# A change to a kernel

A Trainium2 kernel in raw Bass. Each change is traced through the code before it is run; then its result is given, and at the end why.

## The inputs

From the reference program:

~~~python
kernel_name = 'mk_flamingo_gated_d4_seqx_r8_b4f111'
~~~

The reference program's inputs, by name, type and shape:

~~~text
x: float32 [16, 128, 128]
ctx_1024: float32 [16, 128, 128]
mask_BxS2_bk0: bool [16, 128]
mask_Bx1xSxS2_ik1: int32 [16, 1, 128, 128]
mask_Bx1x1xS2_ik0: int32 [16, 1, 1, 128]
g_xattn: float32 [4]
g_ffn: float32 [4]
L0_xattn_ln_x_g: float32 [128]
L0_xattn_ln_x_b: float32 [128]
L0_xattn_ln_l_g: float32 [128]
L0_xattn_ln_l_b: float32 [128]
L0_xattn_q_gamma: float32 [64]
L0_xattn_k_gamma: float32 [64]
L0_xattn_W_q: float32 [128, 128]
L0_xattn_W_kv: float32 [128, 256]
L0_xattn_W_out: float32 [128, 128]
L0_xattn_b_out: float32 [128]
L0_ffn_gate_weight: float32 [16, 128]
L0_ffn_expert_up: float32 [16, 128, 64]
L0_ffn_expert_down: float32 [16, 64, 128]
L0_ffn_shared_up: float32 [128, 256]
L0_ffn_shared_down: float32 [256, 128]
L1_xattn_Wq: float32 [128, 1024]
L1_xattn_Wk: float32 [128, 1024]
L1_xattn_Wv: float32 [128, 1024]
L1_xattn_Wo: float32 [1024, 128]
L1_xattn_bo: float32 [128]
L1_ffn_W_fc: float32 [512, 128]
L1_ffn_b_fc: float32 [512]
L1_ffn_A_fc: float32 [16, 128]
L1_ffn_B_fc: float32 [512, 16]
L1_ffn_W_proj: float32 [128, 512]
L1_ffn_b_proj: float32 [128]
L1_ffn_A_proj: float32 [16, 512]
L1_ffn_B_proj: float32 [128, 16]
L2_xattn_Wq: float32 [128, 128]
L2_xattn_bq: float32 [128]
L2_xattn_Wk: float32 [128, 128]
L2_xattn_bk: float32 [128]
L2_xattn_Wv: float32 [128, 128]
L2_xattn_bv: float32 [128]
L2_xattn_Wo: float32 [128, 128]
L2_xattn_bo: float32 [128]
L2_ffn_gate_w: float32 [8, 128]
L2_ffn_expert_w: float32 [8, 128, 128]
L2_ffn_expert_b: float32 [8, 128]
L2_ffn_combine_w: float32 [128, 128]
L3_xattn_wq: float32 [128, 128]
L3_xattn_bq: float32 [128]
L3_xattn_wk: float32 [128, 128]
L3_xattn_bk: float32 [128]
L3_xattn_wv: float32 [128, 128]
L3_xattn_bv: float32 [128]
L3_xattn_wo: float32 [128, 128]
L3_xattn_bo: float32 [128]
L3_ffn_gate_weight: float32 [32, 128]
L3_ffn_e_score_correction_bias: float32 [32]
L3_ffn_experts_gate_up: float32 [32, 128, 128]
L3_ffn_experts_down: float32 [32, 128, 64]
L3_ffn_shared_gate_w: float32 [128, 128]
L3_ffn_shared_up_w: float32 [128, 128]
L3_ffn_shared_down_w: float32 [128, 128]
~~~

## The kernel

This version passes the check below. Parts that the changes do not touch are left out, as marked.

~~~python
import concourse.bass as bass
from concourse import mybir
from contextlib import ExitStack
F32 = mybir.dt.float32
BF16 = mybir.dt.bfloat16
I32 = mybir.dt.int32
U8 = mybir.dt.uint8
ALU = mybir.AluOpType
ACT = mybir.ActivationFunctionType
AX = mybir.AxisListType
P = 128
NB = 16
T = NB * P
GB = 4
NG = NB // GB
GT = GB * P
# ... lines 17 to 23 left out
C_EB = C_BFC + 4
NCOL = C_EB + 8
R_G, R_BV2, R_BV3, R_SB = 0, 8, 8 + P, 8 + 2 * P
# ... lines 27 to 31 left out
class Kernel:
    def __init__(self, nc, ctx, dram, out):
        self.nc, self.ctx, self.dram, self.out = nc, ctx, dram, out
        self.psum = ctx.enter_context(nc.psum_tensor("psum", [P, 8, 512], F32))
        self.bank = [self.psum[:, i, :] for i in range(8)]
        sb = self.sb
        self.x = sb("x", [P, T])
        self.xnt = sb("xnt", [P, T])
        self.ctx_tok = sb("ctx_tok", [P, T])
        self.ctxt = sb("ctxt", [P, T])
        self.big = [sb(f"big{i}", [P, T]) for i in range(3)]
        self.negb = sb("negb", [P, T])
        self.mask16 = self.negb[:, 0:T // 2].bitcast(BF16)
        self.ident = sb("ident", [P, P])
        self.headmask8 = sb("headmask8", [P, 16])
        self.headmask4 = sb("headmask4", [P, 4])
        self.ones8 = sb("ones8", [P, 4, 32])
        self.ident16 = sb("ident16", [P, P], BF16)
        self.gated_bo = sb("gated_bo", [P, 5, P])
        self.pick8 = sb("pick8", [P, 8])
        self.pick = sb("pick", [P, 8, P], BF16)
        self.mask3i = sb("mask3i", [P, 2 * P], I32)
        self.mask3f = sb("mask3f", [P, 2, 2 * P])
        self.mask3p = sb("mask3p", [P, 3, 2 * P], BF16)
        self.mask3 = sb("mask3", [P, 2 * P], BF16)
        self.cols = sb("cols", [P, NCOL])
        self.rows = sb("rows", [P, NROW])
        self.gate = sb("gate", [P, 8])
        self.minus_half = sb("minus_half", [P, NB])
        self.mv = sb("mv", [P, NB * 2])
        self.rstd = sb("rstd", [P, 5 * NB])
        self.mask0 = sb("mask0", [1, T], U8)
        self.floor = sb("floor", [P, 1])
        self.mask2 = sb("mask2", [P, T], I32)
        self.w = {}
        self.sels = sb("sels", [P, 2048], BF16)
        self.combt = sb("combt", [P, T], BF16)
        self.chosen = self.mask2[0:32, :].bitcast(F32)
        self.own = []
        self.work = sb("work", [P, 13 * 1024])
    def sb(self, name, shape, dt=F32):
        return self.ctx.enter_context(self.nc.sbuf_tensor(name, shape, dt))
# ... lines 74 to 113 left out
    def turn_full_mask(self, sp, set_up, turned):
        sp.wait_ge(set_up, 1)
        for g, to in enumerate(self.turned_masks()[1:], 1):
            at = 32 * g
            sp.dma_start(to[0:P - at, :], self.mask16[at:, :]).then_inc(turned, 16)
            sp.dma_start(to[P - at:, :], self.mask16[0:at, :]).then_inc(turned, 16)
    def full_mask_rows(self, b, g):
        mask = self.turned_masks()[g]
        for r in range(4):
            of, to = slice(32 * r, 32 * r + 32), (r + g) % 4
# ... lines 124 to 147 left out
class Stage:
    def __init__(self, tensor, scalar, vector, gpsimd, sync, ready, added=None, over=None):
        self.tensor, self.scalar, self.vector, self.gpsimd, self.sync = tensor, scalar, vector, gpsimd, sync
        self.ready, self.added, self.over = ready, added, over
# ... lines 152 to 160 left out
class Arena:
    def __init__(self, k, at=0):
        self.k, self.at = k, at
    def take(self, words, pattern=None, **sizes):
        a = self.k.work[:, self.at:self.at + words]
        self.at += words
        assert self.at <= 13 * 1024, self.at
        return a.rearrange(pattern, **sizes) if pattern else a
# ... lines 169 to 187 left out
def load_weights(k, sp, layers):
    for s in layers:
        for dst, src in weights_of_layer(k, s):
            sp.dma_start(dst, src).then_inc(k.late[s], 16)
def place_weights(k):
# ... lines 193 to 198 left out
    k.loaded = {n: k.sem(n + "_loaded") for n in ("x", "second_x", "ctx", "second_ctx", "first", "mask", "xt", "ctxt", "rows")}
def first_loads(k, sp):
    d, half = k.dram, T // 2
    sp.dma_start(k.cols[:, :], d["cols"]).then_inc(k.loaded["first"], 16)
    for n in ("wq0", "wkv0"):
        sp.dma_start(k.w[n][:, :], d[n]).then_inc(k.loaded["first"], 16)
    sp.dma_start(k.x[:, 0:half], d["x"][:, 0:half]).then_inc(k.loaded["x"], 16)
    sp.dma_start(k.x[:, half:T], d["x"][:, half:T]).then_inc(k.loaded["second_x"], 16)
    sp.dma_start(k.mask0[:, :], d["mask0"]).then_inc(k.loaded["mask"], 16)
    sp.dma_start(k.ctx_tok[:, 0:half], d["ctx"][:, 0:half]).then_inc(k.loaded["ctx"], 16)
    sp.dma_start(k.ctx_tok[:, half:T], d["ctx"][:, half:T]).then_inc(k.loaded["second_ctx"], 16)
    sp.dma_start(k.xnt[:, :], d["xt"]).then_inc(k.loaded["xt"], 16)
    sp.dma_start(k.ctxt[:, :], d["ctxt"]).then_inc(k.loaded["ctxt"], 16)
    sp.dma_start(k.rows[:, :], d["rows"]).then_inc(k.loaded["rows"], 16)
    sp.dma_start(k.w["wo0"][:, :], d["wo0"]).then_inc(k.loaded["rows"], 16)
# ... lines 214 to 230 left out
class NormalisedTail:
    def __init__(self, k, a, S, out, per):
        self.k, self.S, self.out, self.per = k, S, out, per
        self.xn = a.take(2 * P * per, "p (n c) -> p n c", n=2)
        self.mv = k.mv[:, :].rearrange("p (b two) -> p b two", two=2)
        self.var, self.r, self.t, self.nr, self.nm = (k.rstd[:, n * NB:(n + 1) * NB] for n in range(5))
        self.links = 0
# ... lines 238 to 241 left out
    def root(self, pool, n):
        S, of = self.S, slice(n * self.per, (n + 1) * self.per)
# ... lines 244 to 252 left out
        pool.tensor_tensor(nm, self.mv[:, of, 0], nr, ALU.mult).then_inc(S["root"], 1)
    def scale(self, act, n):
        S = self.S
# ... lines 256 to 263 left out
    def turn(self, pe, n):
        S = self.S
        pe.wait_ge(S["normed"], n + 1)
        if n:
            pe.wait_ge(S["kept"], n)
# ... lines 269 to 272 left out
    def keep(self, act, n):
        S, w = self.S, self.per * P
        act.wait_ge(S["turned"], n + 1)
        act.activation(self.k.xnt[:, n * w:(n + 1) * w], self.out(n)[:, 0:w], ACT.Copy)\
           .then_inc(S["kept"], 1)
def latent_attention(k):
    nc, bank, psum = k.nc, k.bank, k.psum
# ... lines 280 to 298 left out
    S = {n: k.sem("a0_" + n) for n in
         ("ident", "made", "mask", "gained", "centred", "set", "stats", "rooted", "gates", "fixed", "proj", "put", "sq",
          "sum", "rms", "key", "turn", "tq", "score", "max", "shift", "exp", "inv", "pturn", "pt", "pv", "o", "out",
          "half", "added", "stated", "xb", "sel", "chain", "root", "normed", "turned", "kept")}
    after = NormalisedTail(k, a, S, lambda n: bank[6] if n < 6 else bank[4], 2)
# ... lines 304 to 316 left out
    def tensor(pe):
# ... lines 318 to 325 left out
        def project(n):
            of = slice(n * P, (n + 1) * P)
# ... lines 328 to 339 left out
            pe.matmul(bank[2][:, 0:256], k.ctxt[:, of], other_w, start=True, stop=True).then_inc(S["proj"], 1)
# ... lines 341 to 361 left out
        def turn_weights(n):
# ... lines 363 to 365 left out
            if n >= 6 and n % 2 == 0:
                pe.wait_ge(S["kept"], (n - 6) // 2 + 1)
            elif n == NB - 1:
                pe.wait_ge(S["kept"], 6)
# ... lines 370 to 413 left out
    def scalar(act):
        def weights():
            act.wait_ge(k.loaded["first"], 48)
            act.wait_ge(S["ident"], 6)
            for at, w, gain in ((0, wkv[:, P:2 * P], "ln_l_g"), (P, wq[:, :], "ln_l_g"), (2 * P, wkv[:, 0:P], "ln_l_g"),
                                (3 * P, wkv[:, :], "ln_x_g")):
                act.activation(gained[:, at:at + w.shape[1]], w, ACT.Copy, scale=k.col(gain)).then_inc(S["gained"], 1)
# ... lines 421 to 424 left out
            act.activation(own_w, bank[0][:, 0:384], ACT.Copy).then_inc(S["set"], 1)
            act.activation(other_w, bank[1][:, 0:256], ACT.Copy).then_inc(S["set"], 1)
            act.wait_ge(S["centred"], 2)
            act.activation(own_b, bank[2][:, 0:384], ACT.Copy).then_inc(S["set"], 1)
            act.activation(other_b, bank[3][:, 0:256], ACT.Copy).then_inc(S["set"], 1)
# ... lines 430 to 444 left out
        def keep_weights(n):
# ... lines 446 to 448 left out
            act.activation(probt[:, n % 2, :], bank[6][:, :], ACT.Copy).then_inc(S["pt"], 1)
        def keep_turned(n):
# ... lines 451 to 456 left out
            act.activation(kt[:, n % 2, :], bank[3][:, P:3 * P], ACT.Copy).then_inc(S["tq"], 1)
        def keep_gathered(n):
# ... lines 459 to 461 left out
            act.activation(ot[:, n % 2, :], bank[7][:, 0:P], ACT.Copy).then_inc(S["o"], 1)
# ... lines 463 to 469 left out
        act.wait_ge(k.loaded["rows"], 32)
        act.activation(k.gate[:, :], k.rows[:, R_G:R_G + 8], ACT.Tanh).then_inc(S["gates"], 1)
# ... lines 472 to 492 left out
    def vector(dve):
# ... lines 494 to 498 left out
        def masks():
# ... lines 500 to 506 left out
            dve.tensor_copy(k.pick[:, :, :], k.pick8[:, :].unsqueeze(2).broadcast_to([P, 8, P])).then_inc(S["made"], 1)
# ... lines 508 to 528 left out
        def gated():
            dve.wait_ge(k.loaded["rows"], 32)
# ... lines 531 to 596 left out
    def gpsimd(pool):
# ... lines 598 to 602 left out
        def norms(p):
            of = slice(12 * p, 12 * p + 12)
# ... lines 605 to 640 left out
    def ready(eng, g):
        eng.wait_ge(S["kept"], 2 * g + 2)
    return Stage(tensor, scalar, vector, gpsimd, sync, ready)
def small_head_attention(k, prev, tag, sub, names, bias_q, bias_k, bv, bo, mask_rows, set_mask, weights_of, selectors,
                         turn_mask=None):
    nc, bank, psum = k.nc, k.bank, k.psum
# ... lines 647 to 662 left out
    S = {n: k.sem(f"{tag}_" + n) for n in
         (*(("rotated",) if turn_mask else ()), "setup", "stepped", "zero", "proj", "k", "q", "v", "km", "vp", "score", "max", "sub", "exp", "turn", "pt", "pv",
          "ones", "kept_pv", "token", "inv", "on", "back", "ot", "out", "added", "stated", "xb", "sel", "chain", "root", "normed", "turned", "kept")}
    after = NormalisedTail(k, a, S, lambda n: bank[4], 2)
# ... lines 667 to 675 left out
        at = 144 * g - 16 * (g % 2) + 32 * i
        return vp[:, b % 2, at:at + 32]
    by_token = bank[7][:, 256:512]
    def tensor(pe):
# ... lines 680 to 692 left out
        def score(b):
            c, q = b % 2, qt[:, (b // GB) % 2, (b % GB) * P:(b % GB + 1) * P]
            for half in range(2):
                if b:
                    pe.wait_ge(S["sub"], 2 * b - 1 + half)
# ... lines 698 to 712 left out
        def turn(b, g):
# ... lines 714 to 716 left out
            if g == 0 and b >= 7 and b % 2 == 1:
                pe.wait_ge(S["kept"], (b - 7) // 2 + 1)
# ... lines 719 to 771 left out
        for b in range(NB + 1):
            if 0 < b < NB:
                score(b)
            if b:
# ... lines 776 to 778 left out
                if at := fills(b):
                    if b >= 3:
                        pe.wait_ge(S["on"], b - 2)
                    elif b == 1:
                        prev.ready(pe, NG - 1)
# ... lines 784 to 808 left out
    def gpsimd(pool):
        xv = k.x[:, :].rearrange("p (b c) -> p b c", b=NB)
        def keys(b):
# ... lines 812 to 816 left out
            pool.tensor_tensor(km[:, b % 2, :, :], kb.unsqueeze(1).broadcast_to([P, 4, P]),
                               k.headmask4[:, :].unsqueeze(2).broadcast_to([P, 4, P]),
# ... lines 819 to 825 left out
        for b in range(NB + 1):
# ... lines 827 to 834 left out
                src = vr[:, (m // GB) % 2, (m % GB) * P:(m % GB + 1) * P]
                pool.tensor_tensor(slots(vp[:, m % 2, :], 0),
                                   src.rearrange("p (g i c) -> p g i c", g=4, i=4),
                                   bv.rearrange("p (g i c) -> p g i c", g=4, i=4),
                                   ALU.add).then_inc(S["vp"], 1)
            if b >= 5 and (b - 5) % 2 == 0 and b < 13:
                selector_piece(pool, k, *selectors, S["sel"], (b - 5) // 2)
            if b < NG:
                xg = xv[:, b * GB:(b + 1) * GB, :]
                pool.tensor_tensor(xg, xg, bo.unsqueeze(1).broadcast_to([P, GB, P]), ALU.add)\
                    .then_inc(S["xb"], 1)
            if b >= 5 and b % 2 == 1:
                after.root(pool, (b - 5) // 2)
        after.root(pool, NB // 2 - 2)
        yield
        after.root(pool, NB // 2 - 1)
    def scalar(act):
        def evict(g, which, src):
# ... lines 853 to 857 left out
            else:
                act.activation(vr[:, g % 2, :], src[:, :], ACT.Copy).then_inc(S["v"], 1)
# ... lines 860 to 863 left out
        def exponential(b, half):
            act.wait_ge(S["sub"], 2 * b + half + 1)
            p = prob[:, b % 2, half * 1024:(half + 1) * 1024]
            act.activation(p, p, ACT.Exp).then_inc(S["exp"], 1)
        def keep_gathered(b):
# ... lines 869 to 871 left out
            act.activation(gathered[:, b % 2, :], bank[6][:, 0:256], ACT.Copy).then_inc(S["kept_pv"], 1)
        def keep_back(b):
# ... lines 874 to 876 left out
            act.activation(ot[:, b % 2, :], bank[6][:, 256:256 + P], ACT.Copy).then_inc(S["ot"], 1)
        for b in range(NB):
# ... lines 879 to 884 left out
            for g in range(4):
                act.wait_ge(S["turn"], 4 * b + g + 1)
                act.activation(probt[:, g, :], bank[4 + g % 2][:, :], ACT.Copy).then_inc(S["pt"], 1)
# ... lines 888 to 904 left out
    def vector(dve):
        gate = k.gate[:, sub:sub + 1]
# ... lines 907 to 930 left out
        for b in range(NB):
# ... lines 932 to 938 left out
            for half in range(2):
                s = psum[:, 2 * half:2 * half + 2, :].rearrange("p n (i c) -> p (n i) c", i=4)
                dve.wait_ge(S["max"], 2 * b + half + 1)
                dve.tensor_tensor(prob[:, b % 2, half * 1024:(half + 1) * 1024]
                                  .rearrange("p (h c) -> p h c", c=P), s,
                                  nmax[:, b % 2, 8 * half:8 * half + 8].unsqueeze(2)
                                  .broadcast_to([P, 8, P]), ALU.add).then_inc(S["sub"], 1)
# ... lines 946 to 955 left out
    def ready(eng, g):
        eng.wait_ge(S["kept"], 2 * g + 2)
# ... lines 958 to 963 left out
def wide_attention(k, prev, tag, out_t, loads):
    nc, bank, psum, sub = k.nc, k.bank, k.psum, 2
# ... lines 966 to 977 left out
    S = {n: k.sem(f"{tag}_" + n) for n in
         ("xb", "fill", "fillv", "kq", "v", "score", "max", "sub", "exp", "sum", "inv", "norm", "turn",
          "pt", "pv", "ot", "out", "read", "stated", "chain", "root", "normed", "turned", "kept")}
    after = NormalisedTail(k, a, S, lambda n: bank[7], 1)
    U = 2 * NB
# ... lines 983 to 990 left out
    def sync(sp):
        prev.over(sp)
        sp.wait_ge(k.late[2], k.late_count[2])
        for dst, src in loads:
            sp.dma_start(dst[:, :], src).then_inc(k.late[3], 16)
# ... lines 996 to 998 left out
    def tensor(pe):
# ... lines 1000 to 1010 left out
        def score(u, half):
            if u:
                pe.wait_ge(S["sub"], 2 * u - 1 + half)
# ... lines 1014 to 1016 left out
            for c in range(4):
                for r in range(2):
                    rows, at = slice(64 * r, 64 * r + 64), half * 512 + c * P
# ... lines 1020 to 1068 left out
        for u in range(U + 2):
            ahead = u + 1 < U
# ... lines 1071 to 1104 left out
            if u < U:
# ... lines 1106 to 1109 left out
                if u >= NB + 4:
                    pe.wait_ge(S["kept"], u - NB - 3)
# ... lines 1112 to 1143 left out
    def scalar(act):
        def evict(u, n, src):
            act.wait_ge(S["fill"], 4 * u + n + 1)
            at = slice((n % 2) * 512, (n % 2) * 512 + 512)
            if n < 2:
                act.activation(kt[:, u % 2, at], src[:, :], ACT.Copy).then_inc(S["kq"], 1)
            else:
                act.activation(qt[:, u % 2, at], src[:, :], ACT.Copy, scale=0.125).then_inc(S["kq"], 1)
        def exponential(u, half):
            act.wait_ge(S["sub"], 2 * u + half + 1)
            p = prob[:, u % 2, 8 * half:8 * half + 8, :]
            act.activation(p, p, ACT.Exp).then_inc(S["exp"], 1)
        def keep_turned(u, t):
            act.wait_ge(S["turn"], 4 * u + t + 1)
            act.activation(probt[:, t, :], bank[4 + t % 2][:, :], ACT.Copy).then_inc(S["pt"], 1)
# ... lines 1159 to 1165 left out
        for u in range(U + 1):
            ahead, behind = u + 1 < U, u >= 1
# ... lines 1168 to 1192 left out
            if u < U:
                for j, src in enumerate((bank[7], bank[4])):
                    act.wait_ge(S["fillv"], 2 * u + j + 1)
                    act.activation(v[:, u % 2, j * 512:(j + 1) * 512], src[:, :], ACT.Copy)\
# ... lines 1197 to 1204 left out
    def vector(dve):
        def maximum(u, half):
# ... lines 1207 to 1213 left out
            dve.tensor_tensor(prob[:, u % 2, h, :], s,
                              nmax[:, u % 2, h].unsqueeze(2).broadcast_to([P, 8, P]), ALU.add)\
               .then_inc(S["sub"], 1)
# ... lines 1217 to 1222 left out
        def finish(u):
# ... lines 1224 to 1233 left out
            dve.scalar_tensor_tensor(out=xb, in0=bank[6][:, 0:P], scalar=k.gate[:, sub:sub + 1], in1=xb,
# ... lines 1235 to 1250 left out
    def ready(eng, g):
        eng.wait_ge(S["kept"], GB * (g + 1))
    return Stage(tensor, scalar, vector, gpsimd, sync, ready)
def selector_piece(pool, k, experts, width, sem, piece):
    s = k.sels[:, 0:experts * width].rearrange("p (e c) -> p e c", c=width)
    if piece == 0:
        pool.memset(k.sels[:, 0:experts * width], 0.0).then_inc(sem, 1)
        return
# ... lines 1259 to 1270 stand in the diff
            return a.take(words * n, "p (t e) -> p t e", t=words)
        self.st = a.take(GT)
        self.s, self.w, self.low = take(E), take(E), take(E)
        self.base = take(E) if rbias is not None else self.s
        self.v = take(E + 8 - top)
        self.rep = take(E + 8 - top)
        if groups:
            spare = 8 - top_groups if groups >= 8 else 0
            self.gsc, self.grep = take(groups + spare), take(groups + spare)
            self.gmask = take(groups)
            self.tmp = [take(groups) for _ in range(4)]
        self.tot, self.best = a.take(NB), take(8)
# ... lines 1283 to 1288 stand in the diff
            if prev:
                prev.ready(pe, g)
            pe.matmul(k.bank[self.at][32 * g:32 * g + 32, :], self.gate_w[:, :], k.xnt[:, g * GT:(g + 1) * GT],
                      start=True, stop=True).then_inc(S["logit"], 1)
    def turn(self, pe):
        k, S = self.k, self.S
# ... lines 1295 to 1298 left out
    def turn_back(self, pe, n):
        k, S, rows = self.k, self.S, 3 * self.E
        g, whole = self.turns[n]
# ... lines 1302 to 1304 left out
        for c in range(GB):
            if whole:
                mm = pe.transpose(k.bank[7][0:self.E, c * P:(c + 1) * P], self.w[:, GB * g + c, :], k.ident[:, :])
                continue
            mm = pe.matmul(k.bank[7][0:rows, c * P:(c + 1) * P],
# ... lines 1310 to 1312 left out
    def scores(self, act):
        k, S = self.k, self.S
        act.wait_ge(S["logit"], NG)
        act.activation(self.st, k.bank[self.at][:, :], ACT.Sigmoid if self.kind == "sigmoid" else ACT.Copy)\
           .then_inc(S["st"], 1)
    def exponential(self, act):
        act.wait_ge(self.S["shift"], 1)
        act.activation(self.w, self.s, ACT.Exp).then_inc(self.S["exp"], 1)
    def keep(self, act, n):
        k, S, rows = self.k, self.S, 3 * self.E
# ... lines 1323 to 1329 stand in the diff
           .then_inc(S["comb"], 1)
    def choose(self, dve):
        k, S, E, G, best = self.k, self.S, self.E, self.G, self.best
        s, v, w, low, tot, base, rep, parts = (self.s, self.v, self.w, self.low, self.tot, self.base, self.rep,
                                               self.parts)
        done = [0]
# ... lines 1336 to 1339 left out
        def wide(x, n):
            return x.unsqueeze(2).broadcast_to([P, NB, n])
# ... lines 1342 to 1360 left out
        if self.top < 8:
            dve.memset(v[:, :, E:], self.NONE)
# ... lines 1363 to 1365 left out
        for c in range(GB):
            ins = dve.tensor_copy(s[:, c::GB, :], k.bank[5][:, c * P:(c + 1) * P]
                                  .rearrange("p (g e) -> p g e", e=32)[:, :, 0:E])
        link(ins)
        if self.kind == "softmax":
            link(dve.tensor_reduce(tot, s, AX.X, ALU.max))
            link(dve.tensor_tensor(s, s, wide(tot, E), ALU.subtract))
# ... lines 1373 to 1376 left out
            link(dve.tensor_tensor(v[:, :, 0:E], w, wide(tot, E), ALU.mult))
            mark(rep, v, E, self.top)
            link(dve.scalar_tensor_tensor(out=w, in0=rep[:, :, 0:E], scalar=self.MARK, in1=v[:, :, 0:E],
                                          op0=ALU.is_equal, op1=ALU.mult))
        else:
            gs = E // G
            if self.rbias is not None:
                link(dve.tensor_tensor(base, s, self.rbias.unsqueeze(1).broadcast_to([P, NB, E]), ALU.add))
            q = base.rearrange("p t (g s) -> p t g s", s=gs)
            if G >= 8:
                link(dve.tensor_reduce(self.gsc[:, :, 0:G], q, AX.X, ALU.max))
                mark(self.grep, self.gsc, G, self.top_groups)
                link(dve.tensor_scalar(self.gmask, self.grep[:, :, 0:G], self.MARK, None, ALU.is_equal))
            else:
# ... lines 1391 to 1400 left out
                ranked(self.gsc, self.gmask, self.top_groups, hi1, hi2)
            for b in range(0, NB, 4):
                ins = dve.tensor_tensor(v[:, b:b + 4, 0:E].rearrange("p t (g s) -> p t g s", s=gs),
                                        q[:, b:b + 4], self.gmask[:, b:b + 4, :].unsqueeze(3)
                                        .broadcast_to([P, 4, G, gs]), ALU.mult)
            link(ins)
            mark(rep, v, E, self.top)
            link(dve.scalar_tensor_tensor(out=w, in0=rep[:, :, 0:E], scalar=self.MARK, in1=s,
# ... lines 1409 to 1412 left out
            link(dve.tensor_scalar(tot, tot, self.factor, None, ALU.mult))
            link(dve.tensor_tensor(w, w, wide(tot, E), ALU.mult))
# ... lines 1415 to 1418 left out
def feed_forward(k, prev, tag, sub, tiles, function, ahead, lags, one_down=False, routing=None, spare=(), bias=None,
                 requantise=None, joint=False, on_act=False, head=None):
    nc, bank = k.nc, k.bank
    J = len(tiles)
    N = NG * J
    LAG = 4 if one_down else 2
    ROOT, NORM, TURN = lags
    routed = routing is not None
    second = tiles[0][2] is not None
    last_sub = sub == 7
    a = Arena(k)
# ... lines 1430 to 1439 stand in the diff
        tail = Arena(k, TAIL_AT)
        xn = tail.take(2 * GT, "p (n c) -> p n c", n=2)
        bn, mv = tail.take(6 * GB, "p (b c) -> p b c", b=GB), tail.take(2 * NB, "p (b c) -> p b c", b=NB)
        var, rstd, t, minus, shift = (tail.take(NB) for _ in range(5))
    q = requantise(k, a, bank[3]) if requantise else None
    R = ahead + 3
    ring = [one[:, n * GT:(n + 1) * GT] for one in spare for n in range(NG)][:R]
    ring += [a.take(GT) for _ in range(R - len(ring))]
    assert last_sub or a.at <= TAIL_AT, a.at
    names = ["up", "act", "down", "added"]
    names += ["up2", "second", "prod"] if second else []
    names += ["sel", "made"] if routed else []
    names += ["summed"] if one_down else []
    names += ["biased"] if bias is not None else []
    names += ["stored"] if last_sub else ["stated", "aggr", "chain", "rstd", "normed", "turned", "kept"]
    S = {n: k.sem(f"{tag}_" + n) for n in names}
    weighted = [t[3] is not None for t in tiles]
    W = sum(weighted)
    def made(n):
        return n // J * W + sum(weighted[:n % J + 1])
    weighted_tiles = [n for n in range(N) if weighted[n % J]]
    up_banks = (bank[0], bank[1], bank[3]) if one_down else (bank[0], bank[1])
# ... lines 1462 to 1465 left out
    DOWNS = NG * (J // 2 if one_down else J)
    def wait_ready(eng, n):
        eng.wait_ge(S["prod"] if second else S["act"], n + 1)
    def wait_free(eng, n):
        if n >= R:
            if weighted[(n - R) % J]:
# ... lines 1472 to 1474 left out
    def last(g):
        return (g + 1) * J - 1 + LAG
    def tail_at(m, late):
        for g in range(NG):
            if m == (last(NG - 2) + late + g if joint and late and g < NG - 1 else last(g) + late):
                return g
        return None
    roots = [(0, NG - 1), (NG - 1, NG)] if joint else [(g, g + 1) for g in range(NG)]
    def tensor(pe):
        def up(n):
            g, j = divmod(n, J)
            tokens = slice(g * GT, (g + 1) * GT)
            if prev and j == 0:
                prev.ready(pe, g)
            if n >= B:
                pe.wait_ge(S["act"], n - B + 1)
            pe.matmul(up_banks[n % B][:, :], tiles[j][0], k.xnt[:, tokens], start=True, stop=True)\
              .then_inc(S["up"], 1)
            if second:
                if n >= 2:
                    pe.wait_ge(S["second"], n - 1)
                pe.matmul(bank[2 + n % 2][:, :], tiles[j][2], k.xnt[:, tokens], start=True, stop=True)\
                  .then_inc(S["up2"], 1)
        def select(n):
            g, j = divmod(n, J)
            if n in selected:
                c = selected.index(n)
                pe.wait_ge(r.S["comb"], r.turns.index((g, False)) + 1)
                if c >= 2:
                    pe.wait_ge(S["made"], made(selected[c - 2]))
                pe.matmul(bank[4 + c % 2][:, :], tiles[j][3], k.combt[:, g * GT:(g + 1) * GT],
                          start=True, stop=True).then_inc(S["sel"], 1)
        def down(n):
            g, j = divmod(n, J)
# ... lines 1509 to 1532 left out
        def turn(g):
            pe.wait_ge(S["normed"], g + 1)
            if g:
                pe.wait_ge(S["kept"], g)
# ... lines 1537 to 1540 left out
        if routed:
            pe.wait_ge(k.late[{1: 0, 5: 2, 7: 3}[sub]], k.late_count[{1: 0, 5: 2, 7: 3}[sub]])
# ... lines 1543 to 1557 left out
        for m in range(N + LAG + TURN + 1):
            if m + ahead < N:
                up(m + ahead)
            if m < N:
                select(m)
            if routed and 1 <= m < len(r.turns):
                r.turn_back(pe, m)
            if 0 <= m - LAG < N:
                down(m - LAG)
            if m == N - 1 + LAG:
                yield
            if not last_sub and (g := tail_at(m, TURN)) is not None:
                turn(g)
            if q is not None:
                q.tensor(pe, m)
    def scalar(act):
        def activate(n):
            j = n % J
            act.wait_ge(S["up"], n + 1)
            wait_free(act, n)
            act.activation(ring[n % R], up_banks[n % B][:, :], function,
                           bias=tiles[j][1] if tiles[j][1] is not None else 0.0).then_inc(S["act"], 1)
            if second:
                act.wait_ge(S["up2"], n + 1)
                if n >= 2:
                    act.wait_ge(S["prod"], n - 1)
                act.activation(u[:, n % 2, :], bank[2 + n % 2][:, :], ACT.Copy).then_inc(S["second"], 1)
# ... lines 1585 to 1598 left out
        for n in range(head, ahead):
            if n == 4 and one_down:
# ... lines 1601 to 1604 left out
        for m in range(N + LAG + TURN + 1):
            if m + ahead < N:
                activate(m + ahead)
            if routed and 1 <= m < len(r.turns):
                r.keep(act, m)
            if m == N - 1 + LAG:
                yield
            if on_act and (g := tail_at(m, NORM)) is not None:
                scale_group(g)
            if not last_sub and (g := tail_at(m, TURN)) is not None:
                act.wait_ge(S["turned"], g + 1)
                act.activation(k.xnt[:, g * GT:(g + 1) * GT], turned[:, :], ACT.Copy).then_inc(S["kept"], 1)
    def vector(dve):
        gate = k.gate[:, sub:sub + 1]
        def weigh(n):
            c = made(n) - 1
# ... lines 1621 to 1627 stand in the diff
                dve.wait_ge(S["sel"], s + 1)
            wait_ready(dve, n)
            if c >= H:
                if one_down:
                    dve.wait_ge(S["down"], (n - H) // 2 + 1)
                else:
                    dve.wait_ge(S["down"], weighted_tiles[c - H] + 1)
            dve.tensor_tensor(h3[:, c % H, :], weights, ring[n % R], ALU.mult).then_inc(S["made"], 1)
        def add(g):
            xg = k.x[:, g * GT:(g + 1) * GT]
            dve.wait_ge(S["down"], (g + 1) * (J // 2 if one_down else J))
            if bias is not None:
# ... lines 1640 to 1665 left out
        for m in range(N + LAG + TURN + 1):
            if m < N and weighted[m % J]:
                weigh(m)
            if (g := tail_at(m, 0)) is not None:
                add(g)
                if not last_sub:
                    statistics(g)
            if not last_sub and not on_act and (g := tail_at(m, NORM)) is not None:
                normalise_group(g)
            if q is not None:
                q.vector(dve, m)
    def gpsimd(pool):
# ... lines 1678 to 1684 left out
        def reciprocal_root(n):
            g0, g1 = roots[n]
            done = [(6 if on_act else 5) * n]
            of = slice(g0 * GB, g1 * GB)
# ... lines 1689 to 1693 left out
            link(pool.tensor_scalar(var[:, of], mv[:, of, 1], LN_EPS, None, ALU.add))
            link(pool.tensor_tensor(rstd[:, of], var[:, of], k.minus_half[:, of], ALU.pow))
            link(pool.tensor_tensor(t[:, of], rstd[:, of], rstd[:, of], ALU.mult))
            link(pool.tensor_tensor(t[:, of], t[:, of], var[:, of], ALU.mult))
            if on_act:
                link(pool.tensor_scalar(t[:, of], t[:, of], 0.5, -1.5, ALU.mult, ALU.add))
                link(pool.tensor_tensor(minus[:, of], rstd[:, of], t[:, of], ALU.mult))
                pool.tensor_scalar(rstd[:, of], minus[:, of], -1.0, None, ALU.mult)
                pool.tensor_tensor(shift[:, of], mv[:, of, 0], minus[:, of], ALU.mult)\
                    .then_inc(S["rstd"], g1 - g0)
                return
            link(pool.tensor_scalar(t[:, of], t[:, of], -0.5, 1.5, ALU.mult, ALU.add))
            pool.tensor_tensor(rstd[:, of], rstd[:, of], t[:, of], ALU.mult).then_inc(S["rstd"], g1 - g0)
        yield
        if bias is not None:
            for g in range(NG):
                xg = k.x[:, g * GT:(g + 1) * GT].rearrange("p (b c) -> p b c", b=GB)
                if prev:
                    prev.ready(pool, g)
                pool.tensor_tensor(xg, xg, bias.unsqueeze(1).broadcast_to([P, GB, P]), ALU.add)\
                    .then_inc(S["biased"], 1)
        if second:
            for n in range(N):
                multiply(n)
        for m in range(N + LAG + TURN + 1):
            if m == N - 1 + LAG:
                yield
            if one_down and m < N and m % 2:
                sum_pair(m)
            for n, (_, g1) in enumerate(roots):
                if not last_sub and m == last(g1 - 1) + ROOT:
                    reciprocal_root(n)
    def sync(sp):
        def store(g):
            sp.wait_ge(S["added"], g + 1)
            sp.dma_start(k.out[:, g * GT:(g + 1) * GT], k.x[:, g * GT:(g + 1) * GT]).then_inc(S["stored"], 16)
# ... lines 1730 to 1755 stand in the diff
    def ready(eng, g):
        eng.wait_ge(S["kept"], g + 1)
    def all_added(eng):
        eng.wait_ge(S["added"], NG)
    def over(eng):
        eng.wait_ge(S["down"], DOWNS)
    return Stage(tensor, scalar, vector, gpsimd, sync, ready, all_added, over)
class Requantise:
    def __init__(self, k, a, bank):
        self.k, self.bank = k, bank
        self.peak, self.allpeak, self.per_step, self.step_size, self.spread = (a.take(2) for _ in range(5))
        self.ones, self.turned_max = a.take(P), a.take(2)[0:2, 0:1]
        self.q = a.take(512)
        self.chain, self.peaked, self.reduced, self.lora = (
            k.sem("l1w_" + n) for n in ("chain", "peak", "reduced", "lora"))
        self.weights = (k.w["wfc"], k.w["wproj"])
        self.done = 0
# ... lines 1773 to 1776 left out
    def vector(self, dve, m):
        k, bank, q, step_size, per_step = self.k, self.bank, self.q, self.step_size, self.per_step
# ... lines 1779 to 1784 left out
        elif m == 7:
            dve.wait_ge(self.reduced, 1)
            self.link(dve, dve.tensor_reduce(self.turned_max, bank[0:2, 0:P], AX.X, ALU.max))
            dve.tensor_scalar(self.spread[0:2, :], k.ident[0:2, 0:2], self.turned_max, None, ALU.mult)\
# ... lines 1789 to 1812 left out
    def tensor(self, pe, m):
        k, bank = self.k, self.bank
# ... lines 1815 to 1817 left out
        elif m == 9:
            pe.wait_ge(self.peaked, 3)
            pe.matmul(bank[:, 0:2], self.ones[0:2, :], self.spread[0:2, :], start=True, stop=True)\
# ... lines 1821 to 1830 left out
def build(nc, dram, out):
    ctx = ExitStack()
    with ctx:
        k = Kernel(nc, ctx, dram, out)
# ... lines 1835 to 1838 left out
        up0 = [(cut("up0", j), None, None, k.sels[:, j * P:(j + 1) * P], cut("down0", j)) for j in range(8)]
        up0 += [(cut("sup0", j), None, None, None, cut("sdown0", j)) for j in range(2)]
        up1 = [(cut("wfc", j), k.cols[:, C_BFC + j:C_BFC + j + 1], None, None, cut("wproj", j)) for j in range(4)]
        up2 = [(cut("ew2", j), k.cols[:, C_EB + j:C_EB + j + 1], None, k.sels[:, j * P:(j + 1) * P],
                w["comb2"][:, :]) for j in range(8)]
        up3 = [(cut("g3", j), None, cut("u3", j), k.sels[:, j * P:(j + 1) * P], cut("down3", j)) for j in range(16)]
# ... lines 1845 to 1854 stand in the diff
            return feed_forward(k, prev, "f1", 3, up1, ACT.Gelu, ahead=2, lags=(1, 3, 4), on_act=True,
                                bias=k.gated_bo[:, 3, :])
        def a2(prev):
            return small_head_attention(k, prev, "a2", 4, ("wq2", "wk2", "wv2", "wo2"), k.col("bq2"), k.col("bk2"),
# ... lines 1859 to 1868 stand in the diff
                                        k.set_key_mask, 3, (32, 64))
        def f3(prev):
# ... lines 1871 to 1877 stand in the diff
        k.stages(f1, a2, f2, a3, f3)
def layout(i):
    import numpy as np
    a = {n: np.asarray(v) for n, v in i.items()}
    def t(x):
        return np.ascontiguousarray(x.T)
    def tiles(x):
        n = x.shape[0] // P
        return np.ascontiguousarray(x.reshape(n, P, -1).transpose(1, 0, 2).reshape(P, -1))
    def tok(x):
        return tiles(x.reshape(T, P))
# ... lines 1889 to 1892 left out
    def by_row_group(x):
        rows = np.concatenate([np.concatenate([x[0:8], x[8:16]], axis=1)] * 3 + [np.zeros((8, 2 * P), x.dtype)])
        return np.ascontiguousarray(np.concatenate([rows] * 4))
    d = {
        "x": tok(a["x"]), "xt": t(a["x"].reshape(T, P)), "ctx": tok(a["ctx_1024"]), "ctxt": t(a["ctx_1024"].reshape(T, P)),
        "mask0": a["mask_BxS2_bk0"].reshape(1, T),
        "mask2": np.ascontiguousarray(a["mask_Bx1xSxS2_ik1"].reshape(NB, P, P).transpose(1, 0, 2).reshape(P, T)),
# ... lines 1900 to 1902 left out
        "up0": np.ascontiguousarray(a["L0_ffn_expert_up"].transpose(1, 0, 2).reshape(P, 1024)),
        "down0": tiles(a["L0_ffn_expert_down"].reshape(1024, P)),
        "sup0": a["L0_ffn_shared_up"], "sdown0": tiles(a["L0_ffn_shared_down"]),
        "wq1": a["L1_xattn_Wq"], "wk1": a["L1_xattn_Wk"], "wv1": a["L1_xattn_Wv"],
        "wo1": tiles(a["L1_xattn_Wo"]),
        "wfc": t(a["L1_ffn_W_fc"]), "wproj": tiles(t(a["L1_ffn_W_proj"])),
# ... lines 1909 to 1911 left out
        "gate2": padded(t(a["L2_ffn_gate_w"])),
# ... lines 1913 to 1918 left out
        "down3": tiles(np.ascontiguousarray(a["L3_ffn_experts_down"].transpose(0, 2, 1)).reshape(2048, P)),
# ... lines 1920 to 1932 left out
    d["rows"] = np.ascontiguousarray(np.broadcast_to(row, (P, NROW)))
    return {n: np.ascontiguousarray(v) for n, v in d.items()}
def kernel(**inputs):
    import numpy as np
    import concourse.bacc as bacc
    from concourse.bass_utils import run_bass_kernel_spmd
    nc = bacc.Bacc("TRN2", target_bir_lowering=False, num_devices=1)
# ... lines 1940 to 1946 stand in the diff
    got = np.asarray(r.results[0]["out"])
    return np.ascontiguousarray(got.reshape(P, NB, P).transpose(1, 0, 2))
~~~

## The check

Each version is built for the chip and then run in the instruction-level simulator with its race detector on. The run must end, and the outputs must be finite and agree with the reference within bounds. A version can fail by a data race, a semaphore race, a deadlock, NaN or inf, wrong values, a read of memory that it has not written, or a refusal by the build. The simulator fills memory that was never written with NaN and refuses most reads of bytes that still belong to an earlier tile.

## Change 1, to the kernel above

~~~diff
--- before.py
+++ after.py
@@ -1259,12 +1259,14 @@
     pool.wait_ge(sem, piece)
     pool.affine_select(out=s, in_=s, compare_op=ALU.not_equal, fill=1.0, base=-(piece - 1) * experts,
                        pattern=[[-1, experts], [0, width]], channel_multiplier=1).then_inc(sem, 1)
+SPREAD_ALL = [(0, False), (1, True), (2, True), (3, True)]
+SPREAD_MIDDLE = [(0, False), (0, True), (1, True), (2, True), (3, False)]
+ROWS_OF = {32: 0, 16: 32, 8: 48}
 class Route:
     NONE, MARK = -3e38, 3e38
-    def __init__(self, k, a, tag, E, groups, top_groups, top, kind, gate_w, rbias=None, factor=1.0, spread=False, at=6):
-        self.turns = [(0, False), (0, True), (1, True), (2, True), (3, False)] if spread else \
-            [(g, False) for g in range(NG)]
-        self.spread, self.at = spread, at
+    def __init__(self, k, a, tag, E, groups, top_groups, top, kind, gate_w, rbias=None, factor=1.0, spread=None, at=6):
+        self.turns = spread or [(g, False) for g in range(NG)]
+        self.spread, self.at = bool(spread), at
         self.k, self.E, self.G, self.top_groups, self.top = k, E, groups, top_groups, top
         self.kind, self.gate_w, self.rbias, self.factor = kind, gate_w, rbias, factor
         def take(n, words=NB):
@@ -1283,6 +1285,7 @@
         self.parts = a.take((3 * NB * E + 1) // 2).bitcast(BF16).rearrange("p (t q e) -> p t q e", t=NB, q=3)
         self.S = {n: k.sem(f"{tag}_" + n) for n in
                   ("logit", "st", "turn", "chain", "shift", "exp", "parts", "turn2", "comb", "stored")}
+        self.chosen, self.dram = k.chosen, k.dram["chosen"][ROWS_OF[E]:ROWS_OF[E] + E, :]
     def logits(self, pe, prev, groups):
         k, S = self.k, self.S
         for g in groups:
@@ -1323,7 +1326,7 @@
         g, whole = self.turns[n]
         act.wait_ge(S["turn2"], n + 1)
         if whole:
-            act.activation(k.chosen[0:self.E, g * GT:(g + 1) * GT], k.bank[7][0:self.E, :], ACT.Copy)\
+            act.activation(self.chosen[0:self.E, g * GT:(g + 1) * GT], k.bank[7][0:self.E, :], ACT.Copy)\
                .then_inc(S["comb"], 1)
             return
         act.activation(k.combt[0:rows, g * GT:(g + 1) * GT], k.bank[7][0:rows, :], ACT.Copy)\
@@ -1430,10 +1433,13 @@
     r = Route(k, a, tag + "r", **routing) if routed else None
     H = J if one_down else 3
     h3 = a.take(H * GT, "p (n c) -> p n c", n=H) if routed else None
+    if sub == 1:
+        r.chosen = a.take(T)
     by_dma, WR = routed and r.spread, 4
     spread = a.take(WR * GT, "p (n c) -> p n c", n=WR) if by_dma else None
     landed = [k.sem(f"{tag}_weights{n}") for n in range(WR)] if by_dma else None
-    sent = [n for n in range(8, N - J) if n % J < J - 1] if by_dma else []
+    last_sent = N if by_dma and (NG - 1, True) in r.turns else N - J
+    sent = [n for n in range(8, last_sent) if tiles[n % J][3] is not None] if by_dma else []
     selected = [n for n in range(N) if tiles[n % J][3] is not None and n not in sent]
     u = a.take(2 * GT, "p (n c) -> p n c", n=2) if second else None
     if not last_sub:
@@ -1621,7 +1627,7 @@
             if n in sent:
                 s = sent.index(n)
                 weights = spread[:, s % WR, :]
-                dve.wait_ge(landed[s % WR], 32 * (s // WR + 1))
+                dve.wait_ge(landed[s % WR], 16 * (r.E // W) * (s // WR + 1))
             else:
                 s = selected.index(n)
                 weights = bank[4 + s % 2][:, :]
@@ -1730,26 +1736,30 @@
         def keep_chosen(g):
             of = slice(g * GT, (g + 1) * GT)
             sp.wait_ge(r.S["comb"], r.turns.index((g, True)) + 1)
-            sp.dma_start(k.dram["chosen"][:, of], k.chosen[:, of]).then_inc(r.S["stored"], 16)
+            sp.dma_start(r.dram[:, of], r.chosen[0:r.E, of]).then_inc(r.S["stored"], 16)
         def spread_weights(n):
             g, j = divmod(n, J)
             s = sent.index(n)
             if s >= WR:
                 sp.wait_ge(S["made"], made(sent[s - WR]))
-            for half in range(2):
-                sp.dma_start(spread[64 * half:64 * half + 64, s % WR, :],
-                             k.dram["chosen"][2 * j + half:2 * j + half + 1, g * GT:(g + 1) * GT]
-                             .broadcast_to([64, GT])).then_inc(landed[s % WR], 16)
-        yield
-        yield
-        if last_sub:
-            for g in range(NG - 1):
+            each = r.E // W
+            wide = P // each
+            for part in range(each):
+                sp.dma_start(spread[wide * part:wide * (part + 1), s % WR, :],
+                             r.dram[each * j + part:each * j + part + 1, g * GT:(g + 1) * GT]
+                             .broadcast_to([wide, GT])).then_inc(landed[s % WR], 16)
+        yield
+        if by_dma:
+            kept = [g for g, whole in r.turns if whole]
+            for g in kept:
                 keep_chosen(g)
-            sp.wait_ge(r.S["stored"], 16 * (NG - 1))
+            sp.wait_ge(r.S["stored"], 16 * len(kept))
             for n in sent:
-                if n >= J and n % J == 8:
+                if last_sub and n >= J and n % J == 8:
                     store(n // J - 1)
                 spread_weights(n)
+        yield
+        if last_sub:
             store(NG - 2)
             store(NG - 1)
             sp.wait_ge(S["stored"], 16 * NG)
@@ -1845,10 +1855,10 @@
         up3 += [(w["sg3"][:, :], None, w["su3"][:, :], None, w["sd3"][:, :])]
         g3u3 = [(w["g3"], dram["g3"]), (w["u3"], dram["u3"])]
         def f0(prev):
-            return feed_forward(k, prev, "f0", 1, up0, ACT.Silu, ahead=24, lags=(1, 3, 4), requantise=Requantise,
+            return feed_forward(k, prev, "f0", 1, up0, ACT.Silu, ahead=22, lags=(1, 4, 6), requantise=Requantise,
                                 head=6, spare=(k.ctx_tok, *k.big, k.negb),
                                 routing=dict(E=16, groups=4, top_groups=2, top=4, kind="sigmoid", gate_w=w["gate0"],
-                                             factor=2.5, at=3))
+                                             factor=2.5, at=3, spread=SPREAD_ALL))
         def ab1(prev):
             return wide_attention(k, prev, "ab1", k.big[0], g3u3)
         def f1(prev):
@@ -1859,10 +1869,10 @@
                                         k.rows[:, R_BV2:R_BV2 + P], k.gated_bo[:, 0, :], k.full_mask_rows,
                                         k.set_full_mask, 2, (8, 128), k.turn_full_mask)
         def f2(prev):
-            return feed_forward(k, prev, "f2", 5, up2, ACT.Silu, ahead=12, lags=(4, 7, 8), on_act=True, one_down=True,
+            return feed_forward(k, prev, "f2", 5, up2, ACT.Silu, ahead=12, lags=(4, 9, 11), on_act=True, one_down=True,
                                 spare=(k.big[0], k.big[2], k.negb),
                                 routing=dict(E=8, groups=None, top_groups=None, top=2, kind="softmax",
-                                             gate_w=w["gate2"]))
+                                             gate_w=w["gate2"], spread=SPREAD_ALL))
         def a3(prev):
             return small_head_attention(k, prev, "a3", 6, ("wq3", "wk3", "wv3", "wo3"), k.col("bq3"), k.col("bk3"),
                                         k.rows[:, R_BV3:R_BV3 + P], k.gated_bo[:, 1, :], k.key_mask_rows,
@@ -1871,7 +1881,7 @@
             return feed_forward(k, prev, "f3", 7, up3, ACT.Silu, ahead=16, lags=(0, 0, 0),
                                 spare=(k.big[0], k.big[2], k.negb, k.ctxt),
                                 routing=dict(E=32, groups=8, top_groups=4, top=6, kind="sigmoid", gate_w=w["gate3"],
-                                             rbias=k.rows[:, R_SB:R_SB + 32], factor=2.5, spread=True))
+                                             rbias=k.rows[:, R_SB:R_SB + 32], factor=2.5, spread=SPREAD_MIDDLE))
         def a0(prev):
             return latent_attention(k)
         k.stages(a0, f0, ab1)
@@ -1940,7 +1950,7 @@
     arrays = {f"in_{n}": v for n, v in layout(inputs).items()}
     dram = {n[3:]: nc.dram_tensor(n, v.shape, mybir.dt.from_np(v.dtype), kind="ExternalInput").ap()
             for n, v in arrays.items()}
-    dram["chosen"] = nc.dram_tensor("chosen", (32, T), F32, kind="Internal").ap()
+    dram["chosen"] = nc.dram_tensor("chosen", (56, T), F32, kind="Internal").ap()
     out = nc.dram_tensor("out", (P, T), F32, kind="ExternalOutput").ap()
     build(nc, dram, out)
     r = run_bass_kernel_spmd(nc, [arrays], core_ids=[0])
~~~

### Trace

1. Hunks in order.
 - `SPREAD_ALL`, `SPREAD_MIDDLE`, `ROWS_OF`; `Route.turns` now comes from the argument.
 - `Route.chosen` and `Route.dram`, a row range of DRAM `chosen`.
 - `keep`: ACT copies bank 7 to `self.chosen`.
 - `feed_forward`: with `sub == 1`, `r.chosen = a.take(T)`; `last_sent` and `sent` recomputed. f0 and f2 now also get `spread` and four `landed` semaphores each.
 - `weigh`: the `landed` count becomes `16 * (r.E // W)` per use.
 - `sync`: DMAs generalised and moved between the two yields.
 - f0: `ahead` 24 to 22, lags (1,4,6), spread. f2: lags (4,9,11), spread. f3: same list by name.
 - DRAM `chosen` has 56 rows.

2. Row ranges. E=32 gets rows 0..31, E=16 rows 32..47, E=8 rows 48..55. They are disjoint and end at 56. Both keys 16 and 8 exist, and `dram["chosen"]` is set before `build`. Closed.

3. Which tiles are sent. f0 has J=10, W=8, N=40. `(3, True)` is in the turns, so `last_sent`=40 and `sent` = 10..17, 20..27, 30..37 (24 tiles); `selected` = 0..7. The shared tiles 8, 9, 18, 19 and so on drop out by `tiles[n % J][3] is not None`. f2 has J=8, N=32: `sent` = 8..31, `selected` = 0..7. f3 has J=17, N=68 and `(3, True)` absent, so the limit is 51 and tiles with `n % 17 == 16` drop out: the old list. `select` for f0 and f2 only needs group 0, and `(0, False)` is index 0. f1 has no route; `by_dma and ...` stops before touching `r`.

4. Do the selected rows match the weights? Eight tiles of 128 rows cover 16 experts in f0, so `each`=2, `wide`=64: tile j takes experts 2j and 2j+1. f2: `each`=1, `wide`=128, tile j takes expert j. f3: 32//16=2, as before. Destination `spread[64*part:64*(part+1), s % 4, :]` is [64,512], with the source row broadcast; the Trainium skill allows a source to repeat. Legal for an SP DMA, no cast.

5. Is each byte written before it is read? `turn_back` with `whole` transposes `self.w[:, t, :]` to `bank[7][0:E]`; `keep` writes `self.chosen[0:E, group]`; SP waits `r.S["comb"]` at `index + 1`, that is 2, 3, 4, then copies exactly `r.chosen[0:r.E, of]`. It waits `stored` at 48, the full total of three DMAs, before reading DRAM. Only groups 1..3 are kept, and only groups 1..3 are sent. The wait lines inside `turn_back` are left out; its index-based shape already served f3's mixed list. Closed.

6. The `landed` counts. For f0, tile s=0 takes two DMAs, 32; `weigh(10)` waits 16*2*1=32. At s=4 the wait is 64. For f2 the waits are 16, 32, up to 96 at s=23. Can DMAs of two uses mix on one semaphore? SP issues s=4 only after `made(sent[0])`, f0: 8+1=9, which DVE reaches after its full wait for s=0. So only one use of a slot is in flight, and a full count means the data landed, as the Trainium skill states on the increment by 16. The same wait orders the overwrite of the slot after DVE's read.

7. Can the new chain deadlock in f0? ACT reaches `keep(3)` at m=3 after `activate(25)`. R=25, so `wait_free` concerns tile 0, released by `weigh(0)`, which needs only `comb` 1. PE reaches `turn_back(3)` at m=3 after `select(3)`, waiting `made` 2. Neither needs the spread. SP then supplies tile 10; `down(10)` at m=12 follows. Later, `activate(m+22)` needs tile m-3, whose `down` PE issues at m-1, while `up(m+22)` needs only act m+21. No cycle.
 f2: `activate(15)` at m=3 with R=15 needs tile 0; `weigh(8)` needs `down` 1, which is PE's m=5 work on tiles 0 and 1. No cycle.

8. SP order. The old yields were adjacent; the middle section now runs before the second yield. ab1's `sync` begins with `prev.over(sp)`, waiting all of f0's downs. Had f0's spreads stood after that, SP would block for ever. How `stages` interleaves the pieces is left out. PE, ACT and Pool show the main loop in the middle piece and the tail after the second yield, so the middle piece comes before the next stage's opening on that reading. Closed on the printed structure.

9. New lags. f0 `last` = 11, 21, 31, 41; turns at 17, 27, 37, 47, and the loop ends at 48. `up(39)` is at m=17 before `turn(0)`, and group 0's ups are long done, so overwriting `xnt` group 0 is safe. Group 2's turn, 37, still precedes the yield at 41.
 f2 `last` = 11, 19, 27, 35; scale at 20, 28, 36, 44, turn at 22, 30, 38, 46, loop end 47. The yield is at m=35. Does group 2's turn slipping past it starve a3's opening piece? Formerly it was at 27+8=35, and the yield line stands before the turn line, so it already came after the yield. Group 1's turn at 30 precedes it. ACT's `scale_group(2)` moves from 34 to 36, after the yield, but only feeds that later turn. Every `down` is issued by m=35 before the yield. No new dependence.

10. Space in f0's arena, words: Route 512+768+640+128+64+256+16+128+384 = 2896; h3 1536 gives 4432; `r.chosen` 2048 gives 6480; spread 2048 gives 8528; Requantise 10+128+2+512 = 652 gives 9180; ring 25-20=5 slots, 2560, gives 11740. `TAIL_AT` is left out; the tail takes 1024+24+32+80=1160, so it is at most 12152 if the 13312 limit holds. With `ahead` 24 the sum would be 12764, which cannot fit; 22 is the largest value that can. f2: 1680+4096+2048+1536 = 9360. The exact constant stays unseen.

11. Aliasing. f2 and f3 use `k.chosen`, a view of `mask2`. f0 must not, since layer 2's mask is still in it; hence the arena copy. f2's write follows `logit` at NG, hence a2's last `kept`, so a2's mask use is over. f3's writes follow f2's `stored` through made, down and kept. f0's spread writes follow a0's last `kept` likewise. Work reuse by ab1 is later than all the spreads, because each feeds a `made` and then a `down`.

12. Semaphores. Eight more are created. The printed names sum to about 229 before and 237 after, against the 256 on the core, of which some are reserved; names on lines left out could add to this. No overflow follows from the printed lines.

13. Weighing. No printed count, shape or order fails. The riskiest new access is DVE's read of a `spread` slot, closed by `dve.wait_ge(landed[s % WR], 16 * (r.E // W) * (s // WR + 1))` with SP's wait on `made`. The remaining doubts are the unseen `TAIL_AT`, the semaphore budget and the piece order in `stages`. The forecast is a pass.

Verdict before the run: it passes the check (chance of passing: 80 in 100).

### Result

The version failed with a data race.

~~~text
RaceCondition: Single-core race (core 0)
WRITE(x) without proper synchronization with prior op READ(x) which is Activation instruction #930, but this WRITE is only synchronized with Activation instructions through #929.
Prior Instruction I-12080 : ACT Activation wait:S[f2_turned]>=1 out=[dt.float32@work_set+12128:[[13312, 128], [1, 128]]] in=[dt.float32@x_set+1024:[[2048, 128], [1, 128]], dt.float32@work_set+13280:[[13312, 128], [1, 1]], dt.float32@work_set+13232:[[13312, 128], [1, 1]], 0] func=ActivationFunctionType.Identity 
Current Instruction I-14538 :  PL TensorTensor out=[dt.float32@x_set+1024:[[2048, 128], [1, 512]]] in=[dt.float32@x_set+1024:[[2048, 128], [1, 512]], dt.float32@gated_bo_set+128:[[640, 128], [0, 4], [1, 128]]] op=AluOpType.add  update:S[a3_xb]++1
~~~

## Trying a fix

The message sets Pool's a3 add on x group 2 (I-14538, columns 1024 to 1535) against ACT's earlier read of that group (I-12080, ACT #930). Pool had followed ACT only through #929. The read is `scale_group(2)` of f2, and its wait on `f2_turned` is likely for the two-slot `xn`. Here `last(2)` is 27, so `lags=(4, 9, 11)` moves that read from m=34 to 36, past ACT's yield at 35. It therefore likely follows a3's opening ACT work, which is likely all that Pool's add at b=2 had waited for. Step 9 saw only the later turn as a consumer. The read must precede the yield again: NORM at most 7. A Pool wait would rest on left-out lines. f0 needs nothing: 31+4=35, before 41.

~~~diff
--- before.py
+++ after.py
@@ -1870,5 +1870,5 @@
                                         k.set_full_mask, 2, (8, 128), k.turn_full_mask)
         def f2(prev):
-            return feed_forward(k, prev, "f2", 5, up2, ACT.Silu, ahead=12, lags=(4, 9, 11), on_act=True, one_down=True,
+            return feed_forward(k, prev, "f2", 5, up2, ACT.Silu, ahead=12, lags=(4, 7, 11), on_act=True, one_down=True,
                                 spare=(k.big[0], k.big[2], k.negb),
                                 routing=dict(E=8, groups=None, top_groups=None, top=2, kind="softmax",
~~~

Scales fall at m=18, 26, 34, 42 and turns at 22, 30, 38, 46, so ACT keeps the order of scales and copies that passed before. Group 2's scale again precedes the yield at 35. Its `rstd` comes from Pool at 31, so no wait points forward, and no space or count changes. Group 3 stays after the yield, as in the passing version. A second fault hidden in a3 or f3 is the remaining risk. Chance of passing: 85 in 100.

The patched version passed the check.

The pass confirms that NORM = 7 removes the reported race; it was not run on a chip. It cures the fault and gives up the f2 scaling lag of 9, keeping the turn lag of 11. "Must" is too strong: `prev.ready(pool, b)` before a3's add would order the two as well. The add, `ready` and ACT's loop are printed; only whether that wait could block Pool's queue rests on the left-out `stages`. f0 scales on DVE, whose printed loop has no `yield`, so "before 41" is not its reason. Pool's earlier wait remains a guess at left-out lines. Group 3's scaling stands after the yield in both passing versions; what orders it before the add at b=3 is left out too.

## Why change 1 failed

The rule that decides the case is in the Trainium skill's overview: the engines run in parallel, and only semaphores order them. No printed wait in front of a3's in-place add concerns the previous stage. Before the change, ACT's queue position protected the read: a wait of Pool on a later ACT result, likely of a3's opening, covered it too. A chip could normalise values with the bias already added, depending on timing.

The trace in hindsight. Step 9 went wrong. It computed the move correctly, "`scale_group(2)` moves from 34 to 36, after the yield", and then closed it with "but only feeds that later turn" and "No new dependence". That considered only what the scaling produces. It assumed without checking that nobody overwrites what it reads, namely `k.x` of group 2.

The printed a3 code showed the writer: `xg = xv[:, b * GB:(b + 1) * GB, :]`, followed at once by the in-place add. By contrast, `feed_forward` puts `prev.ready(pool, g)` before its own bias add. Listing the next stage's writers of `x` against work now issued after the `yield` would have raised the question.

Step 13 repeated the miss by ranking the `spread` slots as riskiest.

Step 10's open point can now be settled. Offset 12128 in the message is xn slot 0; 1024+24+32+16 words further on is `rstd` at 13224, with group 2 at 13232, as printed. So `TAIL_AT` is 12128, and f0's 11740 fits. The patched version leaves that sum as it was.

To carry over. When a lag moves an instruction past the point where the next stage's code begins on that engine, check the buffers it reads as well as those it writes: a write in the next stage, in place or not, may have been ordered after those reads only through a wait on an instruction that used to stand later in that queue.
